# Raw Bass macaron block (MoE feed-forward, multi-query attention, MoE feed-forward) with hand-placed semaphores and a software-pipelined attention loop

A Trainium2 kernel in raw Bass, reviewed for correctness before it was run.

## The reference

~~~python
import numpy as np
import jax
import jax.numpy as jnp
def _softmax(x, axis=-1):
    return jax.nn.softmax(x, axis=axis)
def _gelu(x):
    return jax.nn.gelu(x, approximate=True)
def _silu(x):
    return jax.nn.silu(x)
def _sigmoid(x):
    return jax.nn.sigmoid(x)
def _layernorm(x, axis=-1, eps=1e-05):
    m = jnp.mean(x, axis=axis, keepdims=True)
    v = jnp.var(x, axis=axis, keepdims=True)
    return (x - m) / jnp.sqrt(v + eps)
def _scatter_add(tgt, idx, src, axis=0):
    return tgt.at[idx].add(src)
def _segment_sum(src, seg, n):
    return jax.ops.segment_sum(src, seg, n)
kernel_name = 'mk_macaron_d1_jaxref_r8_6863ba'
def setup_inputs(seed: int=0):
    np.random.seed(seed)
    _w = jnp.asarray
    def _L0_attn_setup():
        import jax, jax.numpy as jnp
        import numpy as np
        D_MODEL, H, DK, DV = (128, 16, 64, 64)
        key = jax.random.key(seed)
        ks = jax.random.split(key, 9)
        s = lambda fan_in: 1.0 / np.sqrt(fan_in)
        return {'x': jax.random.normal(ks[0], (2, 256, D_MODEL), dtype=jnp.float32), 'Wq': jax.random.uniform(ks[1], (D_MODEL, H * DK), jnp.float32, -s(D_MODEL), s(D_MODEL)), 'bq': jax.random.uniform(ks[2], (H * DK,), jnp.float32, -s(D_MODEL), s(D_MODEL)), 'Wk': jax.random.uniform(ks[3], (D_MODEL, DK), jnp.float32, -s(D_MODEL), s(D_MODEL)), 'bk': jax.random.uniform(ks[4], (DK,), jnp.float32, -s(D_MODEL), s(D_MODEL)), 'Wv': jax.random.uniform(ks[5], (D_MODEL, DV), jnp.float32, -s(D_MODEL), s(D_MODEL)), 'bv': jax.random.uniform(ks[6], (DV,), jnp.float32, -s(D_MODEL), s(D_MODEL)), 'Wo': jax.random.uniform(ks[7], (H * DV, D_MODEL), jnp.float32, -s(H * DV), s(H * DV)), 'bo': jax.random.uniform(ks[8], (D_MODEL,), jnp.float32, -s(H * DV), s(H * DV))}
    _L0_attn_in = _L0_attn_setup()
    def _L0_ffn_setup():
        import jax, jax.numpy as jnp
        import numpy as np
        K = 2
        key = jax.random.key(seed)
        ks = jax.random.split(key, 9)
        B, S, D, O, E = (4, 128, 128, 128, 8)
        sc = 0.02
        return {'x': jax.random.normal(ks[0], (B, S, D), dtype=jnp.float32), 'gate_w': jax.random.normal(ks[1], (D, E), dtype=jnp.float32) * sc, 'gate_b': jax.random.normal(ks[2], (E,), dtype=jnp.float32) * sc, 'w1': jax.random.normal(ks[3], (E, D, O), dtype=jnp.float32) * sc, 'b1': jax.random.normal(ks[4], (E, O), dtype=jnp.float32) * sc, 'w2': jax.random.normal(ks[5], (E, O, O), dtype=jnp.float32) * sc, 'b2': jax.random.normal(ks[6], (E, O), dtype=jnp.float32) * sc, 'w3': jax.random.normal(ks[7], (E, O, O), dtype=jnp.float32) * sc, 'b3': jax.random.normal(ks[8], (E, O), dtype=jnp.float32) * sc}
    _L0_ffn_in = _L0_ffn_setup()
    _d = {'L0_attn_x': _L0_attn_in['x'], 'L0_attn_Wq': _L0_attn_in['Wq'], 'L0_attn_bq': _L0_attn_in['bq'], 'L0_attn_Wk': _L0_attn_in['Wk'], 'L0_attn_bk': _L0_attn_in['bk'], 'L0_attn_Wv': _L0_attn_in['Wv'], 'L0_attn_bv': _L0_attn_in['bv'], 'L0_attn_Wo': _L0_attn_in['Wo'], 'L0_attn_bo': _L0_attn_in['bo'], 'L0_ffn_gate_w': _L0_ffn_in['gate_w'], 'L0_ffn_gate_b': _L0_ffn_in['gate_b'], 'L0_ffn_w1': _L0_ffn_in['w1'], 'L0_ffn_b1': _L0_ffn_in['b1'], 'L0_ffn_w2': _L0_ffn_in['w2'], 'L0_ffn_b2': _L0_ffn_in['b2'], 'L0_ffn_w3': _L0_ffn_in['w3'], 'L0_ffn_b3': _L0_ffn_in['b3']}
    _x0 = _d['L0_attn_x']
    _d['L0_attn_x'] = jax.random.normal(jax.random.fold_in(jax.random.key(seed), 1), (8, 512, 128), dtype=_x0.dtype)
    del _x0
    return _d
def reference(L0_attn_x, L0_attn_Wq, L0_attn_bq, L0_attn_Wk, L0_attn_bk, L0_attn_Wv, L0_attn_bv, L0_attn_Wo, L0_attn_bo, L0_ffn_gate_w, L0_ffn_gate_b, L0_ffn_w1, L0_ffn_b1, L0_ffn_w2, L0_ffn_b2, L0_ffn_w3, L0_ffn_b3):
    def _L0_attn_ref(x, Wq, bq, Wk, bk, Wv, bv, Wo, bo):
        import jax, jax.numpy as jnp
        import numpy as np
        D_MODEL, H, DK, DV = (128, 16, 64, 64)
        B, S, _ = x.shape
        q = (x @ Wq + bq).reshape(B, S, H, DK)
        k = x @ Wk + bk
        v = x @ Wv + bv
        scores = jnp.einsum('bshd,btd->bhst', q, k) / np.sqrt(DK).astype(x.dtype)
        w = jax.nn.softmax(scores, axis=-1)
        out = jnp.einsum('bhst,btd->bshd', w, v).reshape(B, S, H * DV)
        return out @ Wo + bo
    def _L0_ffn_ref(x, gate_w, gate_b, w1, b1, w2, b2, w3, b3):
        import jax, jax.numpy as jnp
        import numpy as np
        K = 2
        E = gate_w.shape[-1]
        logits = jnp.einsum('bsd,de->bse', x, gate_w) + gate_b
        probs = jax.nn.softmax(logits, axis=1)
        vals, idx = jax.lax.top_k(probs, K)
        h = jax.nn.relu(jnp.einsum('bsd,edo->ebso', x, w1) + b1[:, None, None, :])
        h = jax.nn.relu(jnp.einsum('ebso,eop->ebsp', h, w2) + b2[:, None, None, :])
        y = jax.nn.relu(jnp.einsum('ebso,eop->ebsp', h, w3) + b3[:, None, None, :])
        onehot = jax.nn.one_hot(idx, E, dtype=x.dtype)
        w_tok = jnp.einsum('bske,bsk->bse', onehot, vals)
        ind = onehot.max(axis=2)
        v = jnp.einsum('ebso,bse->eo', y, w_tok)
        out = jnp.einsum('bse,eo->bso', ind, v)
        return out
    x = L0_attn_x
    x = x + 0.5 * _L0_ffn_ref(_layernorm(x, axis=-1), L0_ffn_gate_w, L0_ffn_gate_b, L0_ffn_w1, L0_ffn_b1, L0_ffn_w2, L0_ffn_b2, L0_ffn_w3, L0_ffn_b3)
    x = x + _L0_attn_ref(_layernorm(x, axis=-1), L0_attn_Wq, L0_attn_bq, L0_attn_Wk, L0_attn_bk, L0_attn_Wv, L0_attn_bv, L0_attn_Wo, L0_attn_bo)
    x = x + 0.5 * _L0_ffn_ref(_layernorm(x, axis=-1), L0_ffn_gate_w, L0_ffn_gate_b, L0_ffn_w1, L0_ffn_b1, L0_ffn_w2, L0_ffn_b2, L0_ffn_w3, L0_ffn_b3)
    return x
_drawn_inputs = setup_inputs
def setup_inputs(seed=0):
    import zlib
    import numpy as np
    out = dict(_drawn_inputs(seed))
    spreads = {}
    factors = {'L0_attn_Wq': 4.941,
     'L0_attn_bq': 8.0,
     'L0_attn_Wk': 5.005,
     'L0_attn_bk': 64.0,
     'L0_attn_Wv': 2.986,
     'L0_attn_bo': 9.178,
     'L0_ffn_gate_b': 64.0,
     'L0_ffn_w1': 8.0,
     'L0_ffn_b1': 8.0,
     'L0_ffn_w2': 8.0,
     'L0_ffn_b2': 8.0,
     'L0_ffn_w3': 4.378,
     'L0_attn_bv': 4.343}
    for name, (base, spread) in spreads.items():
        noise = np.random.default_rng([zlib.crc32(name.encode()), seed]).standard_normal(out[name].shape)
        drawn = base * np.exp(spread * noise) if base else spread * noise
        out[name] = jnp.asarray(drawn.astype(out[name].dtype))
    for name, factor in factors.items():
        out[name] = (out[name] * factor).astype(out[name].dtype)
    return out
~~~

## The kernel

A first version; none has passed the check yet.

The kernel keeps all of x in SBUF and runs the first FFN half-step, the attention and the second FFN half-step there, with every cross-engine dependency expressed as a counted semaphore. Expert outputs are reduced against the routing weights straight out of PSUM, and the per-expert vectors are added back with a block-diagonal matmul. The attention scores use one-pass float32r matmuls with q and k split into a rounded high part and a residual. The row maximum is subtracted inside the matmul through an extra contraction row. Maxima, projections and the previous batch's output are interleaved as side steps of the score/exp/weigh loop.

~~~python
from contextlib import ExitStack
import concourse.bass as bass
from concourse import mybir
F32 = mybir.dt.float32
F32R = mybir.dt.float32r
ALU = mybir.AluOpType
ACT = mybir.ActivationFunctionType
AX = mybir.AxisListType
P = 128
EPS = 1e-5
def wait(engine, semaphore, value):
    if isinstance(value, int) and value <= 0:
        return
    engine.wait_ge(semaphore, value)
def macaron_kernel(nc, x, Wq, bq, Wk, bk, Wv, bv, Wo, bo, gate_w, gate_b, w1, b1, w2, b2, w3, b3, out):
    B, S, D = x.shape
    E = gate_w.shape[1]
    DK = Wk.shape[1]
    H = Wq.shape[1] // DK
    TPB = S // P
    NT = B * TPB
    NCH = H * DK // P
    SLOT = 32
    GROUPS = B // TPB
    QUADS = H // TPB
    HPQ = H // QUADS
    STEPS = HPQ * TPB
    SCALE = float(DK) ** -0.5
    assert D == P and E == 8 and DK == 64 and TPB == 4 and HPQ == 4
    with ExitStack() as ctx:
        def sb(name, shape, dt=F32):
            return ctx.enter_context(nc.sbuf_tensor(name, shape, dt))
        def bank(name):
            return ctx.enter_context(nc.psum_tensor(name, [P, 512], F32))
        def sem(name):
            return ctx.enter_context(nc.semaphore(name))
        xs = sb("xs", [P, NT, D])
        ident = sb("ident", [P, P])
        ones = sb("ones", [P, P])
        w1s, w2s, w3s = (sb(n, [P, E, P]) for n in ("w1s", "w2s", "w3s"))
        gws = sb("gws", [P, SLOT])
        wqs = sb("wqs", [P, H * DK])
        wks = sb("wks", [P, 2 * DK])
        wvs = sb("wvs", [P, DK])
        wos = sb("wos", [P, NCH, D])
        R_B1, R_B2, R_B3, R_BQ, R_BO, R_BK, ROWS = 0, E, 2 * E, 3 * E, 3 * E + NCH, 3 * E + NCH + 1, 3 * E + NCH + 2
        brow = sb("brow", [ROWS, P])
        bcol = sb("bcol", [P, ROWS])
        nb3 = sb("nb3", [P, E])
        gbc = sb("gbc", [P, 1])
        bvb = sb("bvb", [P, DK])
        prio = sb("prio", [P, E])
        stats = sb("stats", [P, NT, 6])
        mean = sb("mean", [P, NT])
        mdif = sb("mdif", [P, NT])
        var = sb("var", [P, NT])
        sq = sb("sq", [P, NT])
        std = sb("std", [P, NT])
        rstd = sb("rstd", [P, NT])
        xn = sb("xn", [P, 2, TPB, D])
        xnT = sb("xnT", [P, B, S])
        lgs = sb("lgs", [P, S])
        prs = sb("prs", [P, GROUPS, S])
        gst = sb("gst", [P, GROUPS, 4])
        pt = sb("pt", [P, NT, E])
        ta = sb("ta", [P, NT, E])
        tb = sb("tb", [P, NT, E])
        oh1 = sb("oh1", [P, NT, E])
        oh2 = sb("oh2", [P, NT, E])
        tm = sb("tm", [P, NT])
        wtok = sb("wtok", [P, NT, E])
        indp = sb("indp", [P, NT, SLOT])
        wp = sb("wp", [P, NT, SLOT])
        indT = sb("indT", [P, B, P])
        wT = sb("wT", [P, B, P])
        wb = sb("wb", [P, 2, E, S])
        h1 = sb("h1", [P, 2, S])
        h2 = sb("h2", [P, 2, S])
        vacc = sb("vacc", [P, E, B])
        wsum = sb("wsum", [P, E])
        vv = sb("vv", [P, 2, E])
        vrep = sb("vrep", [P, TPB, SLOT])
        VB = sb("VB", [P, TPB, D])
        wd = nc.dram_tensor("wd", [E, B, TPB, P], F32, kind="Internal").ap()
        QA = sb("QA", [P, QUADS, HPQ, S], F32R)
        QB = sb("QB", [DK + 1, QUADS, HPQ, S], F32R)
        KA = sb("KA", [P, S], F32R)
        KB = sb("KB", [DK + 1, S], F32R)
        KAn = sb("KAn", [P, S], F32R)
        KBn = sb("KBn", [DK, S], F32R)
        V = sb("V", [P, TPB, 2 * DK])
        Vn = sb("Vn", [P, TPB, DK])
        mx = sb("mx", [P, 2, STEPS])
        mT = sb("mT", [STEPS, P], F32R)
        rz = wb[0:DK, 1, 2, :]
        OT = xnT
        PT = wb[:, 0, 0:4, :]
        xaT = wb[:, 1, 0, :]
        yT = wb[:, 1, 1, :]
        psS = [bank("psS0"), bank("psS1")]
        psP = [bank("psP0"), bank("psP1")]
        psO = [bank("psO0"), bank("psO1")]
        X0, X1 = psX = [bank("psX0"), bank("psX1")]
        s_x = [sem(f"x_loaded{b}") for b in range(B)]
        s_wf = sem("ffn_weights_loaded")
        s_wa = sem("attn_weights_loaded")
        s_rows = sem("bias_rows_loaded")
        s_gb = sem("gate_bias_loaded")
        s_zero = sem("zeroed")
        s_id0 = sem("ident_zeroed")
        s_id = sem("ident_ready")
        s_bt = sem("bias_transposed")
        s_bc = sem("bias_columns")
        s_nb3 = sem("negated_b3")
        s_stats = sem("token_stats")
        s_ln = sem("ln_chain")
        s_var = sem("variance_ready")
        s_std = sem("std_ready")
        def ffn_sems(f):
            names = ("xn_done", "xn_transposed", "xnT_ready", "logits_done", "gate_chain", "logits_biased",
                     "gate_exp", "probs_ready", "probs_transposed", "picked", "picks_transposed", "indT_ready",
                     "wT_ready", "wsum_done", "wd_written", "wb_loaded", "l1_done", "l2_done", "l3_done",
                     "relu1_done", "relu2_done", "l3_bank_free", "v_chain", "v_ready", "v_transposed",
                     "VB_ready", "update_done", "x_updated")
            return {n: sem(f"f{f}_{n}") for n in names}
        F = [ffn_sems(0), ffn_sems(1)]
        s_axn = sem("a_xn_done")
        s_x0f, s_x0d = sem("x0_filled"), sem("x0_drained")
        s_x1f, s_x1d = sem("x1_filled"), sem("x1_drained")
        s_khi = sem("k_high")
        s_sw = sem("switched")
        s_qhi = sem("q_high")
        s_qdup = sem("q_high_copied")
        s_s, s_max = sem("scores_for_max"), sem("max_done")
        s_mrow = sem("max_row_placed")
        s_st, s_exp, s_pv = sem("scoresT_done"), sem("exp_done"), sem("pv_done")
        s_rz, s_on = sem("reciprocal_done"), sem("head_normalised")
        s_out = sem("out_written")
        block = ctx.enter_context(nc.Block())
        X0_START, X0_PER_B = 6, 10
        X1_START, X1_PER_B = 2, 7
        def x0_use(b, idx):
            return X0_START + X0_PER_B * b + idx
        def x1_use(b, idx):
            return X1_START - 1 + X1_PER_B * b + idx
        def x0_of_q(b, i, ch):
            if i >= 2:
                return x0_use(b, 2 * (i - 2) + ch)
            if isinstance(b, int) and b == 0:
                return 2 + 2 * i + ch
            return x0_use(b - 1, 6 + 2 * i + ch)
        def x0_of_k(b):
            return 0 if isinstance(b, int) and b == 0 else x0_use(b - 1, 4)
        def x0_of_v(b):
            return 1 if isinstance(b, int) and b == 0 else x0_use(b - 1, 5)
        def x1_of_xt(b):
            return 0 if isinstance(b, int) and b == 0 else x1_use(b - 1, 2)
        def x1_of_mt(b, i):
            if i == 0:
                return 1 if isinstance(b, int) and b == 0 else x1_use(b - 1, 5)
            last = isinstance(b, int) and b == B - 1
            return x1_use(b, {1: 1, 2: 2 if last else 3, 3: 3 if last else 4}[i])
        def x1_of_op(b):
            return x1_use(b, 4 if isinstance(b, int) and b == B - 1 else 6)
        def x1_of_yt(b):
            return x1_use(b, 5) if isinstance(b, int) and b == B - 1 else x1_use(b + 1, 0)
        X1_ALL = X1_START - 1 + X1_PER_B * (B - 1) + 6
        def side_steps(i, n, has_prev, has_next):
            todo = []
            if i == 0 and n == 3 and has_prev:
                todo.append(("y_back", None))
            if n in (2, 6):
                ch = (n - 2) // 4
                if i < 2:
                    todo.append(("q", (0, i + 2, ch)))
                elif has_next:
                    todo.append(("q", (1, i - 2, ch)))
            if i == 1 and has_next:
                if n == 9:
                    todo.append(("x_turn", None))
                if n == 12:
                    todo.append(("k", None))
                if n == 14:
                    todo.append(("v", None))
            if i < QUADS - 1 or has_next:
                first, last = (n * 3 + 1) // 2, ((n + 1) * 3 + 1) // 2
                if n >= 8:
                    first, last = n + 4, n + 5
                for k in range(first, min(last, STEPS)):
                    todo.append(("max", k))
                if n == 13:
                    todo.append(("max_row", None))
            return todo
        def bodies(engine, body):
            body(0, False, True)
            with engine.Fori(1, B - 1) as b:
                body(b, True, True)
            body(B - 1, True, False)
        @block.sync
        def _(sp):
            def load_x(b):
                sp.dma_start(xs[:, TPB * b:TPB * (b + 1), :], x[b].rearrange("(j p) d -> p j d", p=P)).then_inc(s_x[b], 16)
            load_x(0)
            for r, a in ((R_B1, b1), (R_B2, b2), (R_B3, b3), (R_BQ, bq.rearrange("(c p) -> c p", p=P)),
                         (R_BO, bo.rearrange("(c p) -> c p", p=P))):
                sp.dma_start(brow[r:r + a.shape[0], :], a).then_inc(s_rows, 16)
            for c in range(2):
                sp.dma_start(brow[R_BK:R_BK + 1, DK * c:DK * (c + 1)], bk.rearrange("(c p) -> c p", p=DK)).then_inc(s_rows, 16)
            for b in range(1, B):
                load_x(b)
            sp.wait_ge(s_zero, 1)
            sp.dma_start(gws[:, 0:E], gate_w).then_inc(s_gb, 16)
            for j in range(TPB):
                sp.dma_start(gbc[SLOT * j:SLOT * j + E, :], gate_b.rearrange("(e c) -> e c", c=1)).then_inc(s_gb, 16)
            for t, a in ((w1s, w1), (w2s, w2), (w3s, w3)):
                sp.dma_start(t[:, :, :], a.rearrange("e d o -> d e o")).then_inc(s_wf, 16)
            sp.dma_start(wqs[:, :], Wq).then_inc(s_wa, 16)
            for c in range(2):
                sp.dma_start(wks[:, DK * c:DK * (c + 1)], Wk).then_inc(s_wa, 16)
            sp.dma_start(wvs[:, :], Wv).then_inc(s_wa, 16)
            sp.dma_start(wos[:, :, :], Wo.rearrange("(c p) n -> p c n", p=P)).then_inc(s_wa, 16)
            sp.dma_start(bvb[:, :], bv.partition_broadcast(P)).then_inc(s_wa, 16)
            def weights_out(f):
                s = F[f]
                sp.wait_ge(s["wT_ready"], 2)
                for j in range(TPB):
                    sp.dma_start(wd[:, :, j, :], wT[SLOT * j:SLOT * j + E, :, :]).then_inc(s["wd_written"], 16)
                sp.wait_ge(s["wd_written"], 16 * TPB)
                def load_wb(b, slot):
                    sp.dma_start(wb[:, slot, :, :], wd[:, b, :, :].rearrange("e j p -> e (j p)").partition_broadcast(P)
                                 ).then_inc(s["wb_loaded"], 16)
                load_wb(0, 0)
                sp.wait_ge(s["wb_loaded"], 16)
                load_wb(1, 1)
                with sp.Fori(1, B // 2) as c:
                    for slot in range(2):
                        sp.wait_ge(s["wb_loaded"], 32 * c + 16 * slot)
                        sp.wait_ge(s["l3_bank_free"], 2 + 16 * c + 8 * slot - 8)
                        sp.wait_ge(s["wd_written"], 16 * TPB)
                        sp.dma_start(wb[:, slot, :, :], wd[:, bass.ds(2 * c + slot, 1), :, :].rearrange("e o j p -> e (o j p)")
                                     .partition_broadcast(P)).then_inc(s["wb_loaded"], 16)
            def place_max_row(b, i):
                g = QUADS * b + i
                wait(sp, s_x1d, x1_of_mt(b, i) + 1)
                wait(sp, s_st, STEPS * (g - QUADS + 1))
                sp.dma_start(QB[DK:DK + 1, i, :, :].rearrange("o h (j s) -> o (h j) s", j=TPB).bitcast(F32), mT[:, :].bitcast(F32)).then_inc(s_mrow, 16)
            def attention():
                place_max_row(0, 0)
                def body(b, has_prev, has_next):
                    for i in range(1, QUADS):
                        place_max_row(b, i)
                    if has_next:
                        place_max_row(b + 1, 0)
                bodies(sp, body)
            weights_out(0)
            attention()
            weights_out(1)
            for b in range(B):
                sp.wait_ge(F[1]["x_updated"], b + 1)
                sp.dma_start(out[b].rearrange("(j p) d -> p j d", p=P), xs[:, TPB * b:TPB * (b + 1), :]).then_inc(s_out, 16)
            sp.wait_ge(s_out, 16 * B)
        @block.gpsimd
        def _(pool):
            pool.memset(ident[:, :], 0.0).then_inc(s_id0, 1)
            pool.wait_ge(s_id0, 1)
            pool.affine_select(out=ident[:, :], in_=ident[:, :], compare_op=ALU.not_equal, fill=1.0, base=0,
                               pattern=[[-1, P]], channel_multiplier=1).then_inc(s_id, 1)
            def q_copy(b, i, ch):
                wait(pool, s_qhi, 2 * (QUADS * b + i) + ch + 1)
                pool.wait_ge(s_id, 1)
                pool.tensor_copy(QB[0:DK, i, 2 * ch:2 * ch + 2, :], QA[0:DK, i, 2 * ch:2 * ch + 2, :]).then_inc(s_qdup, 1)
            for i in range(2):
                for ch in range(2):
                    q_copy(0, i, ch)
            def body(b, has_prev, has_next):
                for i in range(QUADS):
                    for n in range(STEPS):
                        for stage, arg in side_steps(i, n, has_prev, has_next):
                            if stage == "q":
                                q_copy(b + arg[0], arg[1], arg[2])
            bodies(pool, body)
        @block.tensor
        def _(pe):
            pe.wait_ge(s_id, 1)
            pe.wait_ge(s_rows, 16 * 7)
            pe.transpose(psX[0][:, 0:ROWS], brow[:, :], ident[0:ROWS, 0:ROWS]).then_inc(s_bt, 1)
            def gate(f):
                s = F[f]
                def turn_x(b):
                    pe.wait_ge(s["xn_done"], TPB * (b + 1))
                    wait(pe, s["xnT_ready"], b - 1)
                    for j in range(TPB):
                        mm = pe.transpose(psX[b % 2][:, P * j:P * (j + 1)], xn[:, b % 2, j, :], ident[:, :])
                    mm.then_inc(s["xn_transposed"], 1)
                def logits(b):
                    pe.wait_ge(s["xnT_ready"], b + 1)
                    q = b % TPB
                    pe.matmul(psO[b // TPB][SLOT * q:SLOT * (q + 1), :], gws[:, :], xnT[:, b, :], start=True, stop=True
                              ).then_inc(s["logits_done"], 1)
                if f == 0:
                    pe.wait_ge(s_bc, 1)
                    pe.wait_ge(s_gb, 16 * (1 + TPB))
                else:
                    pe.wait_ge(s_x1d, X1_ALL)
                for b in range(B):
                    turn_x(b)
                    if b:
                        logits(b - 1)
                logits(B - 1)
                for g in range(GROUPS):
                    pe.wait_ge(s["probs_ready"], g + 1)
                    if g == 0:
                        pe.wait_ge(s["xnT_ready"], B)
                    for j in range(TPB):
                        mm = pe.transpose(psX[g][:, P * j:P * (j + 1)], prs[:, g, P * j:P * (j + 1)], ident[:, :])
                    mm.then_inc(s["probs_transposed"], 1)
                pe.wait_ge(s["picked"], 1)
                for src, banks in ((indp, psS), (wp, psP)):
                    for b in range(B):
                        q = b % TPB
                        mm = pe.transpose(banks[b // TPB][:, P * q:P * (q + 1)],
                                          src[:, TPB * b:TPB * (b + 1), :].rearrange("p t e -> p (t e)"), ident[:, :])
                        if q == TPB - 1:
                            mm.then_inc(s["picks_transposed"], 1)
                pe.matmul(psX[0][:, 0:NT * E], ones[:, :], wtok[:, :, :].rearrange("p t e -> p (t e)"), start=True, stop=True
                          ).then_inc(s["picks_transposed"], 1)
            def experts(f):
                s = F[f]
                def layer1(e, m, rhs):
                    wait(pe, s["relu1_done"], m - 1)
                    pe.matmul(psS[e % 2][:, :], w1s[:, e, :], rhs, start=True, stop=True).then_inc(s["l1_done"], 1)
                def layer2(e, m):
                    pe.wait_ge(s["relu1_done"], m + 1)
                    wait(pe, s["relu2_done"], m - 1)
                    pe.matmul(psP[e % 2][:, :], w2s[:, e, :], h1[:, e % 2, :], start=True, stop=True).then_inc(s["l2_done"], 1)
                def layer3(e, m):
                    pe.wait_ge(s["relu2_done"], m + 1)
                    pe.wait_ge(s["l3_bank_free"], m + 1)
                    pe.matmul(psO[e % 2][:, :], w3s[:, e, :], h2[:, e % 2, :], start=True, stop=True).then_inc(s["l3_done"], 1)
                if f == 0:
                    pe.wait_ge(s_wf, 48)
                pe.wait_ge(s["indT_ready"], GROUPS)
                pe.wait_ge(s["wT_ready"], GROUPS)
                layer1(0, 0, xnT[:, 0, :])
                layer1(1, 1, xnT[:, 0, :])
                layer2(0, 0)
                def body(b, has_next):
                    for e in range(E):
                        m = E * b + e
                        if e + 2 < E:
                            layer1(e + 2, m + 2, xnT[:, bass.ds(b, 1), :].rearrange("p o s -> p (o s)"))
                        elif has_next:
                            layer1(e + 2 - E, m + 2, xnT[:, bass.ds(b + 1, 1), :].rearrange("p o s -> p (o s)"))
                        if e + 1 < E:
                            layer2(e + 1, m + 1)
                        elif has_next:
                            layer2(0, m + 1)
                        layer3(e, m)
                with pe.Fori(0, B - 1) as b:
                    body(b, True)
                body(B - 1, False)
            def update(f):
                s = F[f]
                pe.wait_ge(s["v_ready"], 1)
                pe.wait_ge(s["wsum_done"], 1)
                pe.transpose(psX[0][:, 0:P], vrep[:, :, :].rearrange("p j e -> p (j e)"), ident[:, :]).then_inc(s["v_transposed"], 1)
                pe.wait_ge(s["VB_ready"], 1)
                for b in range(B):
                    wait(pe, s["x_updated"], b - 1)
                    pe.matmul(psS[b % 2][:, :], indT[:, b, :], VB[:, :, :].rearrange("p j d -> p (j d)"), start=True, stop=True
                              ).then_inc(s["update_done"], 1)
            def x_turn(b):
                pe.wait_ge(s_axn, b + 1)
                wait(pe, s_x1d, x1_of_xt(b))
                for j in range(TPB):
                    mm = pe.transpose(X1[:, P * j:P * (j + 1)], xn[:, 0, j, :], ident[:, :])
                mm.then_inc(s_x1f, 1)
            def k_proj(b):
                wait(pe, s_x1d, x1_of_xt(b) + 1)
                wait(pe, s_x0d, x0_of_k(b))
                pe.matmul(X0[:, :], wks[:, :], xaT, start=True, stop=True).then_inc(s_x0f, 1)
            def v_proj(b):
                wait(pe, s_x0d, x0_of_v(b))
                for j in range(TPB):
                    mm = pe.matmul(X0[:, DK * j:DK * (j + 1)], xaT[:, P * j:P * (j + 1)], wvs[:, :], start=True, stop=True)
                mm.then_inc(s_x0f, 1)
            def q_proj(b, i, ch):
                c = 2 * i + ch
                wait(pe, s_x0d, x0_of_q(b, i, ch))
                pe.matmul(X0[:, :], wqs[:, P * c:P * (c + 1)], xaT, start=True, stop=True).then_inc(s_x0f, 1)
            def scores_for_max(b, i, k):
                g = QUADS * b + i
                if k == 0:
                    wait(pe, s_x0d, x0_of_q(b, i, 1) + 1)
                    if i == 0:
                        pe.wait_ge(s_khi, b + 1)
                wait(pe, s_max, STEPS * g + k - 1)
                h, j = k // TPB, k % TPB
                pe.matmul(psS[k % 2][:, :], QA[:, i, h, P * j:P * (j + 1)], (KAn if i == 0 else KA)[:, :], start=True, stop=True
                          ).then_inc(s_s, 1)
            def turn_max(b, i):
                pe.wait_ge(s_max, STEPS * (QUADS * b + i + 1))
                wait(pe, s_x1d, x1_of_mt(b, i))
                pe.transpose(X1[0:STEPS, 0:P], mx[:, i % 2, :], ident[:, :]).then_inc(s_x1f, 1)
            def scores(b, i, n):
                g = QUADS * b + i
                N = STEPS * g + n
                h, t = n // TPB, n % TPB
                if n == 0:
                    pe.wait_ge(s_mrow, 16 * (g + 1))
                    pe.wait_ge(s_qdup, 2 * (g + 1))
                    if i == 0:
                        pe.wait_ge(s_sw, b + 1)
                wait(pe, s_exp, N - 1)
                ps = psP[n % 2][:, :]
                pe.matmul(ps, KA[:, P * t:P * (t + 1)], QA[:, i, h, :], start=True, stop=False)
                pe.matmul(ps, KB[:, P * t:P * (t + 1)], QB[:, i, h, :], start=False, stop=True).then_inc(s_st, 1)
            def weigh(b, i, n):
                N = STEPS * (QUADS * b + i) + n
                h, t = n // TPB, n % TPB
                if t == 0:
                    wait(pe, s_on, HPQ * (QUADS * b + i) + h - 1)
                pe.wait_ge(s_exp, N + 1)
                pe.matmul(psO[h % 2][:, :], V[:, t, :], PT[:, n % 4, :], start=(t == 0), stop=(t == TPB - 1)).then_inc(s_pv, 1)
            def out_proj(b):
                wait(pe, s_x1d, x1_of_op(b))
                pe.wait_ge(s_on, H * (b + 1))
                for c in range(NCH):
                    mm = pe.matmul(X1[:, :], wos[:, c, :], OT[:, c, :], start=(c == 0), stop=(c == NCH - 1))
                mm.then_inc(s_x1f, 1)
            def y_back(b):
                wait(pe, s_x1d, x1_of_yt(b))
                for j in range(TPB):
                    mm = pe.transpose(X1[:, P * j:P * (j + 1)], yT[:, P * j:P * (j + 1)], ident[:, :])
                mm.then_inc(s_x1f, 1)
            def attention():
                pe.wait_ge(F[0]["x_updated"], B)
                pe.wait_ge(s_wa, 16 * 6)
                x_turn(0)
                k_proj(0)
                v_proj(0)
                for i in range(2):
                    for ch in range(2):
                        q_proj(0, i, ch)
                for k in range(STEPS):
                    scores_for_max(0, 0, k)
                turn_max(0, 0)
                def body(b, has_prev, has_next):
                    for i in range(QUADS):
                        for n in range(STEPS):
                            scores(b, i, n)
                            for stage, arg in side_steps(i, n, has_prev, has_next):
                                nb, ni = (b, i + 1) if i + 1 < QUADS else (b + 1, 0)
                                if stage == "y_back":
                                    y_back(b - 1)
                                elif stage == "q":
                                    q_proj(b + arg[0], arg[1], arg[2])
                                elif stage == "x_turn":
                                    x_turn(b + 1)
                                elif stage == "k":
                                    k_proj(b + 1)
                                elif stage == "v":
                                    v_proj(b + 1)
                                elif stage == "max":
                                    scores_for_max(nb, ni, arg)
                                elif stage == "max_row":
                                    turn_max(nb, ni)
                            if n:
                                weigh(b, i, n - 1)
                            elif i:
                                weigh(b, i - 1, STEPS - 1)
                    weigh(b, QUADS - 1, STEPS - 1)
                    out_proj(b)
                bodies(pe, body)
                y_back(B - 1)
            gate(0)
            experts(0)
            update(0)
            attention()
            gate(1)
            experts(1)
            update(1)
        @block.scalar
        def _(act):
            act.wait_ge(s_bt, 1)
            act.copy(bcol[:, :], psX[0][:, 0:ROWS]).then_inc(s_bc, 1)
            def root(k):
                act.wait_ge(s_var, k + 1)
                act.activation(std[:, :], var[:, :], ACT.Sqrt).then_inc(s_std, 1)
            def gate(f):
                s = F[f]
                for b in range(B):
                    act.wait_ge(s["xn_transposed"], b + 1)
                    act.copy(xnT[:, b, :], psX[b % 2][:, :]).then_inc(s["xnT_ready"], 1)
                for g in range(GROUPS):
                    act.wait_ge(s["logits_biased"], g + 1)
                    act.activation(prs[:, g, :], lgs[:, :], ACT.Exp, bias=gst[:, g, 0:1], accum_out=gst[:, g, 1:2]
                                   ).then_inc(s["gate_exp"], 1)
                for g in range(GROUPS):
                    act.wait_ge(s["picks_transposed"], GROUPS + g + 1)
                    act.copy(wT[:, TPB * g:TPB * (g + 1), :].rearrange("p b t -> p (b t)"), psP[g][:, :]).then_inc(s["wT_ready"], 1)
            def experts(f):
                s = F[f]
                def relu1(e, m):
                    act.wait_ge(s["l1_done"], m + 1)
                    wait(act, s["l2_done"], m - 1)
                    act.activation(h1[:, e % 2, :], psS[e % 2][:, :], ACT.Relu, bias=bcol[:, R_B1 + e:R_B1 + e + 1]
                                   ).then_inc(s["relu1_done"], 1)
                def relu2(e, m):
                    act.wait_ge(s["l2_done"], m + 1)
                    wait(act, s["l3_done"], m - 1)
                    act.activation(h2[:, e % 2, :], psP[e % 2][:, :], ACT.Relu, bias=bcol[:, R_B2 + e:R_B2 + e + 1]
                                   ).then_inc(s["relu2_done"], 1)
                relu1(0, 0)
                relu1(1, 1)
                relu2(0, 0)
                def body(b, has_next):
                    for e in range(E):
                        m = E * b + e
                        if e + 2 < E or has_next:
                            relu1((e + 2) % E, m + 2)
                        if e + 1 < E or has_next:
                            relu2((e + 1) % E, m + 1)
                with act.Fori(0, B - 1) as b:
                    body(b, True)
                body(B - 1, False)
            def x_turned(b):
                wait(act, s_x1f, x1_of_xt(b) + 1)
                if not (isinstance(b, int) and b == 0):
                    act.wait_ge(s_x0f, x0_of_q(b - 1, QUADS - 1, 1) + 1)
                act.copy(xaT, X1[:, :]).then_inc(s_x1d, 1)
            def k_high(b):
                wait(act, s_x0f, x0_of_k(b) + 1)
                wait(act, s_sw, b)
                if not (isinstance(b, int) and b == 0):
                    act.wait_ge(s_s, STEPS * (QUADS * (b - 1) + 1))
                act.activation(KAn[:, :], X0[:, :], ACT.Identity, bias=bcol[:, R_BK:R_BK + 1]).then_inc(s_khi, 1)
            def q_high(b, i, ch):
                c = 2 * i + ch
                wait(act, s_x0f, x0_of_q(b, i, ch) + 1)
                wait(act, s_st, STEPS * (QUADS * b + i - QUADS + 1))
                for r in range(2):
                    ins = act.activation(QA[0:DK, i, 2 * ch + r, :], X0[DK * r:DK * (r + 1), :], ACT.Identity,
                                         bias=bcol[DK * r:DK * (r + 1), R_BQ + c:R_BQ + c + 1])
                ins.then_inc(s_qhi, 1)
            def exponent(b, i, n):
                N = STEPS * (QUADS * b + i) + n
                act.wait_ge(s_st, N + 1)
                wait(act, s_pv, N - 3)
                act.activation(PT[:, n % 4, :], psP[n % 2][:, :], ACT.Exp, scale=SCALE).then_inc(s_exp, 1)
            def y_bias(b):
                wait(act, s_x1f, x1_of_op(b) + 1)
                act.activation(yT, X1[:, :], ACT.Identity, bias=bcol[:, R_BO:R_BO + 1]).then_inc(s_x1d, 1)
            def attention():
                x_turned(0)
                k_high(0)
                for i in range(2):
                    for ch in range(2):
                        q_high(0, i, ch)
                def body(b, has_prev, has_next):
                    for i in range(QUADS):
                        for n in range(STEPS):
                            exponent(b, i, n)
                            for stage, arg in side_steps(i, n, has_prev, has_next):
                                if stage == "q":
                                    q_high(b + arg[0], arg[1], arg[2])
                                elif stage == "x_turn":
                                    x_turned(b + 1)
                                elif stage == "k":
                                    k_high(b + 1)
                    y_bias(b)
                bodies(act, body)
            root(0)
            gate(0)
            experts(0)
            root(1)
            attention()
            root(2)
            gate(1)
            experts(1)
        @block.vector
        def _(dve):
            for t in (gws, gbc, indp, wp, vrep, VB):
                dve.memset(t[tuple(slice(None) for _ in t.shape)], 0.0)
            dve.memset(ones[:, :], 1.0)
            for e in range(E):
                dve.memset(prio[:, e:e + 1], float(E - e))
            dve.memset(V[:, :, DK:2 * DK], 1.0)
            dve.memset(lgs[0:1, :], -1.0).then_inc(s_rz, 1)
            dve.wait_ge(s_rz, 1)
            dve.tensor_copy(KB[DK:DK + 1, :], lgs[0:1, :]).then_inc(s_zero, 1)
            ln_count = [0]
            def ln_link(ins):
                ln_count[0] += 1
                ins.then_inc(s_ln, 1)
                dve.wait_ge(s_ln, ln_count[0])
            def token_stats(k):
                for t in range(NT):
                    if k == 0 and t % TPB == 0:
                        dve.wait_ge(s_x[t // TPB], 16)
                    ins = dve.bn_stats(stats[:, t, :], xs[:, t, :])
                ins.then_inc(s_stats, 1)
                dve.wait_ge(s_stats, k + 1)
                ln_link(dve.tensor_tensor(mean[:, :], stats[:, :, 1], stats[:, :, 4], ALU.add))
                ln_link(dve.tensor_tensor(mdif[:, :], stats[:, :, 1], stats[:, :, 4], ALU.subtract))
                ln_link(dve.tensor_tensor(var[:, :], stats[:, :, 2], stats[:, :, 5], ALU.add))
                ln_link(dve.tensor_tensor(sq[:, :], mdif[:, :], mdif[:, :], ALU.mult))
                ln_link(dve.tensor_scalar(var[:, :], var[:, :], 1.0 / D, EPS, ALU.mult, ALU.add))
                ln_link(dve.tensor_scalar(mean[:, :], mean[:, :], 0.5, None, ALU.mult))
                dve.scalar_tensor_tensor(out=var[:, :], in0=sq[:, :], scalar=0.25, in1=var[:, :], op0=ALU.mult, op1=ALU.add
                                         ).then_inc(s_var, 1)
                dve.wait_ge(s_std, k + 1)
                ln_link(dve.reciprocal(rstd[:, :], std[:, :]))
            def gate(f):
                s = F[f]
                for b in range(B):
                    wait(dve, s["xn_transposed"], b - 1)
                    for j in range(TPB):
                        t = TPB * b + j
                        dve.tensor_scalar(xn[:, b % 2, j, :], xs[:, t, :], mean[:, t:t + 1], rstd[:, t:t + 1],
                                          ALU.subtract, ALU.mult).then_inc(s["xn_done"], 1)
                count = [0]
                def link(ins):
                    count[0] += 1
                    ins.then_inc(s["gate_chain"], 1)
                    dve.wait_ge(s["gate_chain"], count[0])
                if f == 0:
                    dve.wait_ge(s_gb, 16 * (1 + TPB))
                for g in range(GROUPS):
                    dve.wait_ge(s["logits_done"], TPB * (g + 1))
                    wait(dve, s["gate_exp"], g)
                    link(dve.tensor_scalar(lgs[:, :], psO[g][:, :], gbc[:, 0:1], None, ALU.add))
                    dve.tensor_reduce(gst[:, g, 0:1], lgs[:, :], AX.X, ALU.max, negate=True).then_inc(s["logits_biased"], 1)
                    dve.wait_ge(s["gate_exp"], g + 1)
                    link(dve.reciprocal(gst[:, g, 2:3], gst[:, g, 1:2]))
                    dve.tensor_scalar(prs[:, g, :], prs[:, g, :], gst[:, g, 2:3], None, ALU.mult).then_inc(s["probs_ready"], 1)
                for g in range(GROUPS):
                    dve.wait_ge(s["probs_transposed"], g + 1)
                    src = psX[g][:, :].rearrange("p (j b e) -> p b j e", j=TPB, b=TPB)[:, :, :, 0:E]
                    dst = pt[:, TPB * TPB * g:TPB * TPB * (g + 1), :].rearrange("p (b j) e -> p b j e", b=TPB)
                    for q in range(TPB):
                        ins = dve.tensor_copy(dst[:, q], src[:, q])
                    link(ins)
                tmb = tm[:, :].unsqueeze(2).to_broadcast([P, NT, E])
                prb = prio[:, :].unsqueeze(1).to_broadcast([P, NT, E])
                for oh, left in ((oh1, pt), (oh2, tb)):
                    link(dve.tensor_reduce(tm[:, :], left[:, :, :], AX.X, ALU.max))
                    link(dve.tensor_tensor(ta[:, :, :], left[:, :, :], tmb, ALU.is_equal))
                    link(dve.tensor_tensor(ta[:, :, :], ta[:, :, :], prb, ALU.mult))
                    link(dve.tensor_reduce(tm[:, :], ta[:, :, :], AX.X, ALU.max))
                    link(dve.tensor_tensor(oh[:, :, :], ta[:, :, :], tmb, ALU.is_equal))
                    if oh is oh1:
                        link(dve.scalar_tensor_tensor(out=tb[:, :, :], in0=oh[:, :, :], scalar=-2.0, in1=pt[:, :, :],
                                                      op0=ALU.mult, op1=ALU.add))
                link(dve.tensor_tensor(indp[:, :, 0:E], oh1[:, :, :], oh2[:, :, :], ALU.add))
                link(dve.tensor_tensor(wtok[:, :, :], indp[:, :, 0:E], pt[:, :, :], ALU.mult))
                dve.tensor_copy(wp[:, :, 0:E], wtok[:, :, :]).then_inc(s["picked"], 1)
                for g in range(GROUPS):
                    dve.wait_ge(s["picks_transposed"], g + 1)
                    dve.tensor_copy(indT[:, TPB * g:TPB * (g + 1), :].rearrange("p b t -> p (b t)"), psS[g][:, :]
                                    ).then_inc(s["indT_ready"], 1)
                dve.wait_ge(s["picks_transposed"], 2 * GROUPS + 1)
                dve.tensor_reduce(wsum[:, :], psX[0][:, 0:NT * E].rearrange("p (t e) -> p e t", e=E), AX.X, ALU.add
                                  ).then_inc(s["wsum_done"], 1)
            def experts(f):
                s = F[f]
                dve.tensor_scalar(nb3[:, :], bcol[:, R_B3:R_B3 + E], -1.0, None, ALU.mult).then_inc(s["l3_bank_free"], 2)
                dve.wait_ge(s["l3_bank_free"], 2)
                def body(c, slot):
                    b = 2 * c + slot
                    dve.wait_ge(s["wb_loaded"], 16 * b + 16)
                    for e in range(E):
                        dve.wait_ge(s["l3_done"], E * b + e + 1)
                        z = psO[e % 2][:, :]
                        dve.scalar_tensor_tensor(out=z, in0=z, scalar=nb3[:, e:e + 1], in1=wb[:, slot, e, :], op0=ALU.max,
                                                 op1=ALU.mult, accum_out=vacc[:, e, bass.ds(b, 1)]
                                                 ).then_inc(s["l3_bank_free"], 1)
                with dve.Fori(0, B // 2) as c:
                    for slot in range(2):
                        body(c, slot)
            def update(f):
                s = F[f]
                count = [0]
                def link(ins):
                    count[0] += 1
                    ins.then_inc(s["v_chain"], 1)
                    dve.wait_ge(s["v_chain"], count[0])
                dve.wait_ge(s["l3_bank_free"], 2 + B * E)
                dve.wait_ge(s["wsum_done"], 1)
                link(dve.tensor_reduce(vv[:, 0, :], vacc[:, :, :], AX.X, ALU.add))
                link(dve.tensor_tensor(vv[:, 1, :], bcol[:, R_B3:R_B3 + E], wsum[:, :], ALU.mult))
                link(dve.tensor_tensor(vv[:, 0, :], vv[:, 0, :], vv[:, 1, :], ALU.add))
                dve.tensor_scalar(vrep[:, :, 0:E], vv[:, 0:1, :].to_broadcast([P, TPB, E]), 0.5, None, ALU.mult
                                  ).then_inc(s["v_ready"], 1)
                dve.wait_ge(s["v_transposed"], 1)
                for j in range(TPB):
                    ins = dve.tensor_copy(VB[SLOT * j:SLOT * (j + 1), j, :], psX[0][SLOT * j:SLOT * (j + 1), 0:P])
                ins.then_inc(s["VB_ready"], 1)
                for b in range(B):
                    dve.wait_ge(s["update_done"], b + 1)
                    xb = xs[:, TPB * b:TPB * (b + 1), :].rearrange("p j d -> p (j d)")
                    dve.tensor_tensor(xb, xb, psS[b % 2][:, :], ALU.add).then_inc(s["x_updated"], 1)
            def x_normal(b):
                wait(dve, s_x1f, 0 if isinstance(b, int) and b == 0 else x1_of_xt(b - 1) + 1)
                for j in range(TPB):
                    if isinstance(b, int):
                        t = slice(TPB * b + j, TPB * b + j + 1)
                    else:
                        t = bass.ds(TPB * b + j, 1)
                    ins = dve.tensor_scalar(xn[:, 0, j, :], xs[:, t, :].rearrange("p o d -> p (o d)"), mean[:, t], rstd[:, t],
                                            ALU.subtract, ALU.mult)
                ins.then_inc(s_axn, 1)
            def k_low(b):
                dve.wait_ge(s_khi, b + 1)
                dve.scalar_tensor_tensor(out=KBn[:, :], in0=X0[0:DK, :], scalar=bcol[0:DK, R_BK:R_BK + 1], in1=KAn[0:DK, :],
                                         op0=ALU.add, op1=ALU.subtract).then_inc(s_x0d, 1)
            def v_bias(b):
                wait(dve, s_x0f, x0_of_v(b) + 1)
                dve.tensor_tensor(Vn[:, :, :], X0[:, 0:TPB * DK].rearrange("p (j d) -> p j d", j=TPB),
                                  bvb[:, :].unsqueeze(1).to_broadcast([P, TPB, DK]), ALU.add).then_inc(s_x0d, 1)
            def q_low(b, i, ch):
                c = 2 * i + ch
                wait(dve, s_qhi, 2 * (QUADS * b + i) + ch + 1)
                for r in range(2):
                    rows = slice(DK * r, DK * (r + 1))
                    ins = dve.scalar_tensor_tensor(out=QA[DK:2 * DK, i, 2 * ch + r, :], in0=X0[rows, :],
                                                   scalar=bcol[rows, R_BQ + c:R_BQ + c + 1], in1=QA[0:DK, i, 2 * ch + r, :],
                                                   op0=ALU.add, op1=ALU.subtract)
                ins.then_inc(s_x0d, 1)
            def row_max(b, i, k):
                dve.wait_ge(s_s, STEPS * (QUADS * b + i) + k + 1)
                dve.tensor_reduce(mx[:, i % 2, k:k + 1], psS[k % 2][:, :], AX.X, ALU.max).then_inc(s_max, 1)
            def max_turned(b, i):
                wait(dve, s_x1f, x1_of_mt(b, i) + 1)
                wait(dve, s_mrow, 16 * (QUADS * b + i))
                dve.tensor_copy(mT[:, :], X1[0:STEPS, 0:P]).then_inc(s_x1d, 1)
            def switch(b):
                wait(dve, s_pv, H * TPB * b)
                wait(dve, s_x0d, x0_of_v(b) + 1)
                dve.tensor_copy(KA[:, :], KAn[:, :])
                dve.tensor_copy(KB[0:DK, :], KBn[:, :])
                dve.tensor_copy(V[:, :, 0:DK], Vn[:, :, :]).then_inc(s_sw, 1)
            def normalise(b, i, h):
                hd = H * b + HPQ * i + h
                dve.wait_ge(s_pv, TPB * (hd + 1))
                dve.reciprocal(rz, psO[h % 2][DK:2 * DK, :]).then_inc(s_rz, 1)
                if not (isinstance(b, int) and b == 0):
                    dve.wait_ge(s_x1f, x1_of_op(b - 1) + 1)
                dve.wait_ge(s_rz, hd + 2)
                dve.tensor_tensor(OT[DK * (h % 2):DK * (h % 2 + 1), 2 * i + h // 2, :], psO[h % 2][0:DK, :], rz, ALU.mult
                                  ).then_inc(s_on, 1)
            def add_y(b):
                wait(dve, s_x1f, x1_of_yt(b) + 1)
                if isinstance(b, int):
                    xb = xs[:, TPB * b:TPB * (b + 1), :]
                else:
                    xb = xs[:, bass.ds(TPB * b, TPB), :]
                dve.tensor_tensor(xb, xb, X1[:, :].rearrange("p (j d) -> p j d", j=TPB), ALU.add).then_inc(s_x1d, 1)
            def attention():
                x_normal(0)
                k_low(0)
                v_bias(0)
                switch(0)
                for i in range(2):
                    for ch in range(2):
                        q_low(0, i, ch)
                for k in range(STEPS):
                    row_max(0, 0, k)
                max_turned(0, 0)
                def body(b, has_prev, has_next):
                    for i in range(QUADS):
                        for n in range(STEPS):
                            if i == 1 and n == 7 and has_next:
                                x_normal(b + 1)
                            for stage, arg in side_steps(i, n, has_prev, has_next):
                                nb, ni = (b, i + 1) if i + 1 < QUADS else (b + 1, 0)
                                if stage == "y_back":
                                    add_y(b - 1)
                                elif stage == "q":
                                    q_low(b + arg[0], arg[1], arg[2])
                                elif stage == "k":
                                    k_low(b + 1)
                                elif stage == "v":
                                    v_bias(b + 1)
                                elif stage == "max":
                                    row_max(nb, ni, arg)
                                elif stage == "max_row":
                                    max_turned(nb, ni)
                            if n and n % TPB == 0:
                                normalise(b, i, n // TPB - 1)
                            elif n == 0 and i:
                                normalise(b, i - 1, HPQ - 1)
                    normalise(b, QUADS - 1, HPQ - 1)
                    if has_next:
                        switch(b + 1)
                bodies(dve, body)
                add_y(B - 1)
            token_stats(0)
            dve.wait_ge(s_bc, 1)
            gate(0)
            experts(0)
            update(0)
            dve.wait_ge(F[0]["x_updated"], B)
            token_stats(1)
            attention()
            dve.wait_ge(s_x1d, X1_ALL)
            token_stats(2)
            gate(1)
            experts(1)
            update(1)
_INS = ["L0_attn_x", "L0_attn_Wq", "L0_attn_bq", "L0_attn_Wk", "L0_attn_bk", "L0_attn_Wv", "L0_attn_bv", "L0_attn_Wo",
        "L0_attn_bo", "L0_ffn_gate_w", "L0_ffn_gate_b", "L0_ffn_w1", "L0_ffn_b1", "L0_ffn_w2", "L0_ffn_b2", "L0_ffn_w3",
        "L0_ffn_b3"]
def kernel(**inputs):
    import numpy as _np
    import concourse.bacc as _bacc
    from concourse import mybir as _mybir
    from concourse.bass_utils import run_bass_kernel_spmd as _run
    nc = _bacc.Bacc("TRN2", target_bir_lowering=False, num_devices=1)
    arrays, args = {}, []
    for name in _INS:
        a = _np.ascontiguousarray(inputs[name])
        arrays[f"in_{name}"] = a
        args.append(nc.dram_tensor(f"in_{name}", a.shape, _mybir.dt.from_np(a.dtype), kind="ExternalInput").ap())
    shape = inputs["L0_attn_x"].shape
    args.append(nc.dram_tensor("out_0", shape, _mybir.dt.float32, kind="ExternalOutput").ap())
    macaron_kernel(nc, *args)
    r = _run(nc, [arrays], core_ids=[0])
    return r.results[0]["out_0"]
~~~

## The check

The check is the build for the chip, then a run in the instruction-level simulator with its race detector on. The run must end, and the outputs must be finite and agree with the reference within bounds. The ways it can end:

A. it passes
B. a data race: two accesses to the same memory (SBUF, PSUM or DRAM) that nothing orders, a PSUM bank conflict among them
C. a semaphore race: a wait that different increments can meet, or an increment or clear that is not ordered with a wait and can change what the wait sees
D. deadlock or hang: instructions wait on each other for ever, whether the build finds the cycle, the simulator stops, or the run times out
E. NaN or inf turns up in an output or on the way
F. wrong values: finite, but they differ from the reference by more than the check allows
G. a read of memory that was never written or still holds another tile's data, or an access out of bounds
H. the build refuses the kernel: no space, an operand or instruction that the hardware rules do not allow, or a check of the builder such as low-precision accumulation
I. the chip stops the program with an error

## The review, before the run

**Space.** The eight PSUM tensors fill the eight banks. The SBUF tensors sum to about 211,900 bytes per partition against about 212,800 usable, so they fit with roughly 900 bytes spare. About 96 semaphores are declared.

**X0 numbering.** The prologue uses indices 0..5. Each body but the last then issues q(b,2), q(b,3), k(b+1), v(b+1), q(b+1,0), q(b+1,1), which is 10 uses and matches `X0_PER_B`. Every drain increment comes from Vector; in `k_low` and `q_low` it comes after `s_khi` or `s_qhi` shows that Scalar has read the bank. Safe.

**X1 numbering.** A body uses y_back, mt1, x_turn, mt2, mt3, mt(b+1,0), out_proj, which is 7. The last body with the closing `y_back` after it uses 6, ending at index 55, so `X1_ALL` = 56. Scalar and Vector both increment `s_x1d`, but each drain waits for its own fill and each fill waits for the previous drain. The increments are therefore ordered.

**Score/exp/weigh ring.**
- psP reuse waits `s_exp` ≥ N-1.
- PT has four slots and waits `s_pv` ≥ N-3.
- psO waits `s_on` ≥ hd-1.
- psS waits `s_max` ≥ 16g+k-1.

All are exact. The sixteen maxima are issued by n=11 and turned at n=13. No cycle appears between the PE, Scalar and Vector orders.

**K, Q and max-row reuse.** `k_high` waits for `s_sw` and for quad 0's score reads. `q_high` waits for the previous batch's scores of the same quad. `max_turned` waits `s_mrow` ≥ 16g, so only one row DMA is in flight. Safe.

**FFN.**
- `l3_bank_free` starts at 2 and Sync waits 2+8(b-1) before reloading a wb slot, which is correct.
- The wb loads go one at a time, so counts of 16 are unambiguous.
- `wd_written` is waited at its full 64.
- `picks_transposed` reaches 5 and its waits match.

**Aliases.** PT, xaT, yT and rz lie in wb, and OT is xnT. Each phase change is ordered through `x_updated`, `picked`, `wT_ready` or, for `xnT` after the attention, `xn_transposed`.

**Same-engine reads.** The Vector chains are linked by waits. `bcol` reaches Scalar's later reads through PE's wait on `s_bc`.

**Numerics.** bn_stats merging, softmax over the sequence, tie-breaking by `prio` and the b3·wsum correction agree with the reference. A rounded maximum only shifts each row uniformly.

**Least trusted: operands in `q_low`.** For r=1, `rows` is 64:128. The instruction is `scalar_tensor_tensor` with `in0=X0[rows, :]` in PSUM, `scalar=bcol[rows, ...]` in SBUF from partition 64, and `in1=QA[0:DK, ...]` in SBUF from partition 0.

The Trainium skill's VectorE page says the compiler back end compares the start partitions of the SBUF inputs of `scalar_tensor_tensor`, pointer scalar included. It refuses the instruction with NCC_IBIR297 when they differ. Here 64 meets 0. The stated exemption is for a pointer scalar in PSUM, and `bcol` is in SBUF. `k_low` is fine because both its SBUF inputs start at 0. The r=0 case is fine too. `normalise` has only one SBUF input.

Nothing in the code avoids the r=1 form, and it is emitted for every odd head. The hang described on that page needs two SBUF tensor inputs, so the issue is legality and not a chip hang.

**Smaller build doubts.**
- `.then_inc(s["l3_bank_free"], 2)` is a compute increment above 1.
- `place_max_row` copies [16,128] into a [1,16,128] view.
- That same DMA writes bitcast F32 into a tensor that a float32r matmul reads.

If the build accepts the mixed start partitions, the synchronisation looks good enough to pass.

A 0.31, B 0.04, C 0.03, D 0.03, E 0.02, F 0.05, G 0.02, H 0.48, I 0.02

Forecast: H.

## The result

The version failed with a data race.

~~~text
RaceCondition: Single-core race (core 0)
WRITE(wb) without proper synchronization with prior op READ(wb) which is DVE instruction #397, but this WRITE is only synchronized with DVE instructions through #396.
Prior Instruction I-4768 : DVE TensorTensor wait:S[reciprocal_done]>=16 out=[dt.float32@xnT_set+3584:[[4096, 64], [1, 512]]] in=[dt.float32@psO0_set:[[512, 64], [1, 512]], dt.float32@wb_set+5120:[[8192, 64], [1, 512]]] op=AluOpType.mult  update:S[head_normalised]++1
Current Instruction I-4773 : DVE Reciprocal wait:S[pv_done]>=64 out=[dt.float32@wb_set+5120:[[8192, 64], [1, 512]]] in=[dt.float32@psO1_set+32768:[[512, 64], [1, 512]]]  update:S[reciprocal_done]++1
~~~

## The repair

A later version passed the same check. Against the failing version:

~~~diff
--- before.py
+++ after.py
@@ -234,15 +234,11 @@
                 load_wb(1, 1)
                 with sp.Fori(1, B // 2) as c:
                     for slot in range(2):
-                        sp.wait_ge(s["wb_loaded"], 32 * c + 16 * slot)
-                        sp.wait_ge(s["l3_bank_free"], 2 + 16 * c + 8 * slot - 8)
-                        sp.wait_ge(s["wd_written"], 16 * TPB)
+                        sp.wait_ge(s["l3_bank_free"], 2 + E * (2 * c + slot - 1) + 1)
                         sp.dma_start(wb[:, slot, :, :], wd[:, bass.ds(2 * c + slot, 1), :, :].rearrange("e o j p -> e (o j p)")
                                      .partition_broadcast(P)).then_inc(s["wb_loaded"], 16)
             def place_max_row(b, i):
-                g = QUADS * b + i
                 wait(sp, s_x1d, x1_of_mt(b, i) + 1)
-                wait(sp, s_st, STEPS * (g - QUADS + 1))
                 sp.dma_start(QB[DK:DK + 1, i, :, :].rearrange("o h (j s) -> o (h j) s", j=TPB).bitcast(F32), mT[:, :].bitcast(F32)).then_inc(s_mrow, 16)
             def attention():
                 place_max_row(0, 0)
@@ -267,8 +263,9 @@
                                pattern=[[-1, P]], channel_multiplier=1).then_inc(s_id, 1)
             def q_copy(b, i, ch):
                 wait(pool, s_qhi, 2 * (QUADS * b + i) + ch + 1)
-                pool.wait_ge(s_id, 1)
-                pool.tensor_copy(QB[0:DK, i, 2 * ch:2 * ch + 2, :], QA[0:DK, i, 2 * ch:2 * ch + 2, :]).then_inc(s_qdup, 1)
+                q = QA[0:DK, i, 2 * ch:2 * ch + 2, :].bitcast(F32)
+                one = ones[0:DK, 0:1].unsqueeze(2).to_broadcast([DK, 2, S])
+                pool.tensor_tensor(QB[0:DK, i, 2 * ch:2 * ch + 2, :], q, one, ALU.mult).then_inc(s_qdup, 1)
             for i in range(2):
                 for ch in range(2):
                     q_copy(0, i, ch)
@@ -743,6 +740,7 @@
             def normalise(b, i, h):
                 hd = H * b + HPQ * i + h
                 dve.wait_ge(s_pv, TPB * (hd + 1))
+                wait(dve, s_on, hd)
                 dve.reciprocal(rz, psO[h % 2][DK:2 * DK, :]).then_inc(s_rz, 1)
                 if not (isinstance(b, int) and b == 0):
                     dve.wait_ge(s_x1f, x1_of_op(b - 1) + 1)
~~~

## Which parts matter

Each of these was run through the same check:

- only the part of the repair at lines 237 to 239 (from `sp.wait_ge(s["wb_loaded"], 32 * c + 16 * slot)`) of the failing version: failed with a data race, as before
- only the part of the repair at lines 243 to 245 (from `g = QUADS * b + i`) of the failing version: failed with a data race, as before
- only the part of the repair at lines 270 to 271 (from `pool.wait_ge(s_id, 1)`) of the failing version: failed with a data race, as before
- only the part of the repair at lines 746 to 746 (from `dve.reciprocal(rz, psO[h % 2][DK:2 * DK, :]).then_inc(s_rz, 1)`) of the failing version: passed the check

## Why

The fault is in `normalise`. Every head writes its reciprocal into one buffer, `rz = wb[0:DK, 1, 2, :]`, with `dve.reciprocal(rz, psO[h % 2][DK:2 * DK, :]).then_inc(s_rz, 1)`. The `tensor_tensor` that follows reads that buffer. Before the next head's reciprocal overwrites it, `normalise` waits only on `s_pv`, and that count does not by itself say that the previous head's multiply has finished.

The two instructions can be placed.
- `s_rz` gets one increment from the setup memset, so the reciprocal of head hd brings it to hd+2. The prior instruction waits `reciprocal_done>=16`, so it is the multiply of head 14. Its output `xnT_set+3584` is 7·512, the column 2·3+2//2 of i=3, h=2.
- The later reciprocal waits `pv_done>=64`, which is 4·(hd+1) for hd=15.
- `wb_set+5120` is slot 1, expert row 2 (4096+1024), which is `rz`.

The value 64 of `s_pv` does not carry the multiply of head 14. For head 15, `weigh` at t=0 waits `s_on` ≥ 12+3-1 = 14, which covers heads 0 to 13. Vector's own earlier wait on `s_rz` covers head 14's reciprocal, which by code order is the instruction just before the multiply. That matches "through #396" against read #397.

Earlier heads escape through accidental ordering.
- Within quads 0 to 2, and in quad 3 when another batch follows, `scores_for_max` waits `s_max`. That shows a `row_max` later in Vector's queue than the previous multiply has finished.
- Across the quad boundaries, `scores(b, i, 0)` waits `s_mrow`, which follows `max_turned` at n=13, after the multiply at n=12.

Head 15 has neither. The last row maximum is at n=11, head 14's multiply is at n=12, and the final `weigh` comes before the next batch's `scores`. By the same count, heads 12 to 15 of the last batch are also uncovered, since its quad 3 has no maxima (not run).

The repair that matters is `wait(dve, s_on, hd)` before the reciprocal. Only the multiplies increment `s_on`, once per head, so the value hd means heads 0 to hd-1 have finished reading `rz`. Vector waits only for its own earlier work, so the wait adds no cycle. It is a real ordering and not a way of hiding the report. That part alone passed.

The other three parts each failed alone with a data race, and the version with only the `s_on` wait passed without them:
- the `wb` reload waits, which drop two waits and raise the `l3_bank_free` threshold by one;
- the removed `s_st` wait in `place_max_row`;
- the GPSIMD copy turned into a multiply by one, with the `s_id` wait removed.

None of them is needed for this check. Why they were made is not settled by the evidence.

## On a chip

Probably only the checker objects. The Trainium skill's VectorE page gives a model in which a Vector instruction is held until all earlier ones finish when its PSUM input starts in another quadrant than the last PSUM read: here the reciprocal reads psO1 from partition 64, and the reads before it (the multiply, then `max_turned`) start at partition 0. That page calls it a model and measures stale data for same-engine read-after-write, not for this write-after-read; no run on a chip is shown.

## The review in hindsight

The forecast rested on `q_low` being refused for mixed start partitions. `q_low` is unchanged in the versions that passed, so this check accepts it; whether the compiler back end's comparison of start partitions was applied is not shown.

The fault was passed over in two lines. "The Vector chains are linked by waits" was true of `ln_link` and `link`, but `normalise` is a Vector chain too. Its write to `rz` was never compared with the previous head's read. "Each phase change is ordered" looked at `rz` only as an alias across phases, not as a single buffer reused by every head.

The ring check "psO waits `s_on` ≥ hd-1" was correct for two banks. It also held the clue: that wait leaves out the latest multiply, so through that wait alone `s_pv` cannot vouch for a buffer that has only one slot. Following the last head of a batch, where no `row_max` comes between, would have shown the gap.

Its reading of the `wb` reload threshold and of the max-row reuse held: the version with only the `s_on` wait passed with both as they were.

## What to carry to other kernels

For every scratch buffer, compare its slot count with how far back the semaphore proves completion. A wait that is right for a two-bank ring is one use short for a single buffer. In raw semaphore code the race check does not take program order on the Vector engine as completion, so a write after a read there needs a wait or an explicit drain as well, the wait its own or one met through another engine. Look at the last trip and the pipeline tail first, where side work that happened to supply the ordering may be missing.
